# A change to a kernel

A Trainium2 kernel in raw Bass. Each change is traced through the code before it is run; then its result is given, and at the end why.

## The inputs

From the reference program:

~~~python
kernel_name = 'mk_seq_preln_d1_jaxref_r8_92be91'
_drawn_inputs = setup_inputs
def setup_inputs(seed: int=0):
    np.random.seed(seed)
    _w = jnp.asarray
    def _L0_attn_setup():
        import jax, jax.numpy as jnp
        import numpy as np
        B, L, D = (2, 256, 256)
        H, HK = (32, 8)
        HD = D // H
        W = 128
        key = jax.random.key(seed)
        ks = jax.random.split(key, 5)
        s = 1.0 / np.sqrt(D).astype(np.float32)
        return {'x': jax.random.normal(ks[0], (B, L, D), jnp.float32), 'wq': jax.random.normal(ks[1], (D, D), jnp.float32) * s, 'wk': jax.random.normal(ks[2], (D, HK * HD), jnp.float32) * s, 'wv': jax.random.normal(ks[3], (D, HK * HD), jnp.float32) * s, 'wo': jax.random.normal(ks[4], (D, D), jnp.float32) * s}
    _L0_attn_in = _L0_attn_setup()
    def _L0_ffn_setup():
        import jax, jax.numpy as jnp
        import numpy as np
        E, TOPK, H, I, NSH = (8, 2, 256, 640, 2)
        B, S = (2, 128)
        key = jax.random.key(seed)
        ks = jax.random.split(key, 8)
        sc = 0.02
        return {'x': jax.random.normal(ks[0], (B, S, H), dtype=jnp.float32), 'w_router': jax.random.normal(ks[1], (E, H), dtype=jnp.float32), 'wg': jax.random.normal(ks[2], (E, I, H), dtype=jnp.float32) * sc, 'wu': jax.random.normal(ks[3], (E, I, H), dtype=jnp.float32) * sc, 'wd': jax.random.normal(ks[4], (E, H, I), dtype=jnp.float32) * sc, 'sg': jax.random.normal(ks[5], (NSH, I, H), dtype=jnp.float32) * sc, 'su': jax.random.normal(ks[6], (NSH, I, H), dtype=jnp.float32) * sc, 'sd': jax.random.normal(ks[7], (NSH, H, I), dtype=jnp.float32) * sc}
    _L0_ffn_in = _L0_ffn_setup()
    _d = {'L0_attn_x': _L0_attn_in['x'], 'L0_attn_wq': _L0_attn_in['wq'], 'L0_attn_wk': _L0_attn_in['wk'], 'L0_attn_wv': _L0_attn_in['wv'], 'L0_attn_wo': _L0_attn_in['wo'], 'L0_ffn_w_router': _L0_ffn_in['w_router'], 'L0_ffn_wg': _L0_ffn_in['wg'], 'L0_ffn_wu': _L0_ffn_in['wu'], 'L0_ffn_wd': _L0_ffn_in['wd'], 'L0_ffn_sg': _L0_ffn_in['sg'], 'L0_ffn_su': _L0_ffn_in['su'], 'L0_ffn_sd': _L0_ffn_in['sd']}
    _x0 = _d['L0_attn_x']
    _d['L0_attn_x'] = jax.random.normal(jax.random.fold_in(jax.random.key(seed), 1), (2, 1024, 256), dtype=_x0.dtype)
    del _x0
    return _d
def setup_inputs(seed=0):
    import zlib
    import numpy as np
    out = dict(_drawn_inputs(seed))
    spreads = {}
    factors = {'L0_ffn_w_router': 3.41, 'L0_ffn_wg': 2.991, 'L0_ffn_wu': 2.963, 'L0_ffn_wd': 2.961}
    for name, (base, spread) in spreads.items():
        noise = np.random.default_rng([zlib.crc32(name.encode()), seed]).standard_normal(out[name].shape)
        drawn = base * np.exp(spread * noise) if base else spread * noise
        out[name] = jnp.asarray(drawn.astype(out[name].dtype))
    for name, factor in factors.items():
        out[name] = (out[name] * factor).astype(out[name].dtype)
    return out
~~~

## The kernel

This version passes the check below. Parts that the changes do not touch are left out, as marked.

~~~python
from contextlib import ExitStack
import numpy as np
import concourse.bass as bass
from concourse import mybir
P = 128
B, L, D = 2, 1024, 256
T = B * L
NT = T // P
H, KV, HD = 32, 8, 8
REP = H // KV
BAND = 128
E, TOPK, I, NSH = 8, 2, 640, 2
KD = D // P
KI = I // P
NC = 4
CT = T // NC
TPC = CT // P
NG = B * KV
# ... lines 19 to 27 left out
NTILE = TOPK * T // P + E
NSLOT = NTILE * P
ALU = mybir.AluOpType
ACT = mybir.ActivationFunctionType
AX = mybir.AxisListType.X
F32 = mybir.dt.float32
BF16 = mybir.dt.bfloat16
I32 = mybir.dt.int32
U32 = mybir.dt.uint32
ds = bass.ds
QC, KT = L // 512, L // P
UNITS = QC * KT
# ... lines 40 to 43 left out
FIRST = 1
# ... lines 45 to 51 left out
    qc, kt = divmod(u, KT)
# ... lines 53 to 62 left out
def build(nc, x, wq, wk, wv, wo, wr, wexp, wsh, out):
    q_scr = nc.dram_tensor("q_scr", [PARTS, NG, HD, REP * L], BF16).ap()
# ... lines 65 to 72 stand in the diff
            return ctx.enter_context(nc.sbuf_tensor(name, shape, dt))[tuple(slice(None) for _ in shape)]
# ... lines 74 to 80 stand in the diff
        rstd = sb("rstd", [P, TPC])
        wo_sb = sb("wo_sb", [P, KD, D])
        wr_sb = sb("wr_sb", [P, KD, E])
        logits = sb("logits", [P, NT, E])
# ... lines 85 to 96 stand in the diff
        onesb = sb("onesb", [P, P], BF16)
        WEXP = KD * 2 * I + KI * D
        arena = sb("arena", [P, E * WEXP])
        top = [0]
        def carve(n):
            a = arena[:, top[0]:top[0] + n]
            top[0] += n
            assert top[0] <= E * WEXP, top[0]
            return a
        wshare = sb("wshare", [P, NSH, WEXP])
        prob = carve(RING * 512).rearrange("p (c q) -> p c q", c=RING)
        ring_end = top[0]
        top[0] = 0
        xn1 = carve(2 * TPC * D).rearrange("p (s t d) -> p s t d", s=2, d=D)
        x1T = carve(2 * KD * CT).rearrange("p (s k t) -> p s k t", s=2, k=KD)
# ... lines 112 to 127 stand in the diff
        wv_sb = carve(KD * KV * HD).rearrange("p (k n) -> p k n", k=KD)
        vaug = carve(NG * KT * 32).rearrange("p (g t c) -> p g t c", g=NG, t=KT)
# ... lines 130 to 137 stand in the diff
        norms = carve(NC)
        norm = carve(1)
        norm_row = carve(6)
        flag = carve(1).bitcast(I32)
        shift_by = carve(1)
# ... lines 143 to 149 stand in the diff
            n = int(np.prod(shape))
            a = wshare[:, :, :].rearrange("p j n -> p (j n)")[:, top_w[0]:top_w[0] + n]
            top_w[0] += n
            assert top_w[0] <= NSH * WEXP
            return a
        xsb = carve_w(2, D).rearrange("p (s d) -> p s d", s=2)
        xsT = carve_w(2, KD, P).rearrange("p (s k t) -> p s k t", s=2, k=KD)
        gact = carve_w(2, I).rearrange("p (s i) -> p s i", s=2)
# ... lines 158 to 172 stand in the diff
        s_ready, s_free, masked, p_free, acc_free = (sem(n) for n in ("s_ready", "s_free", "masked", "p_free", "acc_free"))
        v_staged = sem("v_staged")
# ... lines 175 to 190 stand in the diff
        a_sq, a_norm, u_norm, u_top, u_root, u_row, u_bias, u_flag = (sem(n) for n in (
            "a_sq", "a_norm", "u_norm", "u_top", "u_root", "u_row", "u_bias", "u_flag"))
# ... lines 193 to 199 stand in the diff
        QK_STORE = 16 * 3
        STACK_IN = 16 * 2 * PARTS
        PAIR_IN = STACK_IN + 16
        block = ctx.enter_context(nc.Block())
        def wait_apart(eng, what, value):
            eng.wait_ge(what, value)
            eng.sem_inc(apart, 1)
        def layernorm(eng, src, dst, base, n0, xn_done, round_):
            n = n0
            for t in range(TPC):
                nc.vector.bn_stats(stats[:, t, :], src(t)).then_inc(dve_step, 1)
                n += 1
            for t in range(TPC):
                wait_apart(eng, dve_step, base + n0 + t + 1)
                nc.vector.bn_aggr(meanvar[:, t, :], stats[:, t, :]).then_inc(dve_step, 1)
                n += 1
            eng.wait_ge(dve_step, base + n)
            nc.vector.tensor_scalar(rstd[:, :], meanvar[:, :, 1], EPS, None, ALU.add).then_inc(ln_var, 1)
# ... lines 218 to 220 left out
            eng.wait_ge(dve_step, base + n)
# ... lines 222 to 227 left out
            last.then_inc(xn_done, 1)
            return n
# ... lines 230 to 236 stand in the diff
                             x[b * L:(b + 1) * L, :].rearrange("(t p) d -> p t d", p=P)).then_inc(x_half[b], 16)
            for dst, w in ((wq_sb, wq), (wk_sb, wk), (wv_sb, wv), (wo_sb, wo), (wr_sb, wr)):
                sp.dma_start(dst, w.rearrange("(k p) n -> p k n", p=P)).then_inc(w_in, 16)
            for j in range(NSH):
                sp.dma_start(wshare[:, j, :], wsh[j]).then_inc(wsh_in, 16)
            sp.wait_ge(zero_ready, 1)
            for n in range(2):
# ... lines 244 to 252 stand in the diff
                    for m in range(3):
                        sp.wait_ge(a_p2, (b * QC + qc) * 3 + m + 1)
                        rows = (q_rows[:, ds(b * (H * HD) + m * P, P), qc * CT:(qc + 1) * CT] if m < 2 else
                                k_scr[:, ds(b * (KV * HD), KV * HD), qc * CT:(qc + 1) * CT])
                        r = P if m < 2 else KV * HD
                        sp.dma_start(rows.rearrange("a r t -> r a t"), parts[0:r, qc, m, :, :]).then_inc(qk_stored[qc], 16)
            for qc in range(QC):
                sp.wait_ge(qk_stored[qc], B * QK_STORE + FIRST)
            sp.wait_ge(shift_stored, 32 + FIRST)
            sp.wait_ge(const, N_CONST)
            def load_stack(n, s, sems):
                for r in range(PARTS):
                    sp.dma_start(qst[r * 24:(r + 1) * 24, s, :, :],
                                 q_scr[:, ds(n, 1)].rearrange("a o d x -> (o a) d x")).then_inc(sems, 16)
# ... lines 267 to 270 left out
            with sp.If(sp.value_load(flag[0:1, 0:1], min_val=0, max_val=1) > 0):
# ... lines 272 to 278 left out
                sp.wait_ge(m_scores, NG * REP * KT + FIRST)
            def load_pair(n, s):
                load_stack(n, s, st_in[s])
                sp.dma_start(qst[ROWS:ROWS + SHIFT_ROWS, s, :, :],
                             shift_scr[ds(n, 1)].rearrange("o a (h t) q -> (o a) h (t q)", h=REP)).then_inc(st_in[s], 16)
            def store_acc(n, qc):
                sp.wait_ge(acc_free, n * QC + (2 + qc + 1))
                for h in range(REP):
                    sp.dma_start(o_scr[qc, ds(n, 1), h, :, :].rearrange("o r t -> (o r) t"),
                                 osb[32 * h:32 * h + 2 * HD, qc, :]).then_inc(o_stored[qc], 16)
# ... lines 289 to 295 left out
                    store_acc(n, 1)
            load_pair(0, 0)
# ... lines 298 to 344 stand in the diff
            def step(ins):
                n[0] += 1
# ... lines 347 to 349 left out
            nc.gpsimd.affine_select(out=ident[:, :], in_=ident[:, :], compare_op=ALU.not_equal, fill=1.0, base=0,
                                    pattern=[[-1, P]], channel_multiplier=1).then_inc(first_const, 1)
            nc.gpsimd.memset(zero[:, :], 0.0).then_inc(zero_ready, 1)
            step(nc.gpsimd.memset(headsum[:, :, :], 1.0))
            for w, rows in enumerate((REP * HD, HD)):
                step(nc.gpsimd.affine_select(out=headsum[:, w, :], in_=headsum[:, w, :], compare_op=ALU.is_ge, fill=0.0,
                                             base=0, pattern=[[-rows, 32]], channel_multiplier=1))
                nc.gpsimd.affine_select(out=headsum[:, w, :], in_=headsum[:, w, :], compare_op=ALU.is_ge, fill=0.0,
                                        base=rows - 1, pattern=[[rows, 32]], channel_multiplier=-1) \
                    .then_inc(first_const, 1)
            step(nc.gpsimd.memset(vaug[:, :, :, :], 0.0))
            nc.gpsimd.memset(vaug[:, :, :, HD:2 * HD], 1.0).then_inc(first_const, 1)
            nc.gpsimd.memset(qst[:, :, :, :].bitcast(F32), 0.0).then_inc(const, 1)
            nc.gpsimd.memset(kst[:, :, :], 1.0).then_inc(const, 1)
            nc.gpsimd.memset(ones_row[:, :], 1.0).then_inc(const, 1)
            step(nc.gpsimd.memset(before[:, :], 1.0))
            nc.gpsimd.affine_select(out=before[:, :], in_=before[:, :], compare_op=ALU.is_gt, fill=0.0, base=0,
                                    pattern=[[1, P]], channel_multiplier=-1).then_inc(const, 1)
# ... lines 368 to 374 stand in the diff
            wide = (2 * KT - 1) * P
            step(nc.gpsimd.memset(bandmask[:, :], MASKED))
            step(nc.gpsimd.affine_select(out=bandmask[:, :], in_=bandmask[:, :], compare_op=ALU.is_gt, fill=0.0,
                                         base=(KT - 1) * P, pattern=[[-1, wide]], channel_multiplier=1))
            nc.gpsimd.affine_select(out=bandmask[:, :], in_=bandmask[:, :], compare_op=ALU.is_ge, fill=0.0,
                                    base=BAND - (KT - 1) * P, pattern=[[1, wide]], channel_multiplier=-1) \
                .then_inc(band_ready, 1)
            with pool.Fori(0, NG) as n_:
                for u in range(UNITS):
                    for qt, own in masked_tiles(u):
                        wait_apart(pool, s_free, n_ * NGR + (2 + last_group(u) + 1))
                        c0 = u * REP % RING
                        ap = prob[:, c0:c0 + REP, qt * P:(qt + 1) * P]
                        last = nc.gpsimd.affine_select(
# ... lines 389 to 415 stand in the diff
            def root(n):
                act.wait_ge(ln_var, n)
# ... lines 418 to 437 left out
            act.sem_inc(p_free, UNITS)
            with act.Fori(0, NG) as n:
                for k, (c, m) in enumerate(GROUPS):
                    back, u = freed_by(k)
                    act.wait_ge(p_free, n * UNITS + (UNITS * (1 - back) + u + 1))
# ... lines 443 to 445 left out
                        bias=shift_by[:, 0:1], scale=SCALE).then_inc(s_free, 1)
            def x2_out(c):
# ... lines 448 to 459 stand in the diff
                        x2_out(c + 1)
            root(NC + 1)
            x2_out(0)
            with act.Fori(0, NC - 1) as c:
# ... lines 464 to 469 stand in the diff
                nc.scalar.copy(xsT[:, p, :, :], ps[:, 7, 0:D].rearrange("p (k t) -> p k t", k=KD)).then_inc(e_xT, 1)
            def gate(j, p):
# ... lines 472 to 482 left out
            gate(NTILE - 1, 1)
        @block.vector
        def _(dve):
# ... lines 486 to 491 stand in the diff
            dve.wait_ge(first_const, N_FIRST)
            with dve.Fori(0, B) as b:
                for qc in range(QC):
# ... lines 495 to 497 left out
                for qc in range(QC):
                    c = b * QC + qc
                    dve.wait_ge(a_v, c + 1)
                    nc.vector.tensor_copy(vaug[:, ds(b * KV, KV), qc * TPC:(qc + 1) * TPC, 0:HD],
                                          ps[:, 5, 0:TPC * KV * HD].rearrange("p (t g d) -> p g t d", t=TPC, g=KV)) \
                        .then_inc(a_vsb, 1)
                    for m in range(3):
                        r = P if m < 2 else KV * HD
                        dve.wait_ge(a_p0, c * 3 + m + 1)
                        nc.vector.tensor_tensor(rem[0:r, qc, m, :], ps[0:r, 2 + m, :], parts[0:r, qc, m, 0, :],
                                                ALU.subtract).then_inc(a_rem, 1)
# ... lines 509 to 534 left out
            base = NC * A_DVE
# ... lines 536 to 557 left out
            def pair_out(g, s, more):
                for qc in range(QC):
                    dve.wait_ge(p_free, g * UNITS + (UNITS + (qc + 1) * KT))
                    dve.wait_ge(o_stored[qc], g * (16 * REP) + FIRST)
                    nc.vector.tensor_copy(osb[:, qc, :], ps[:, 6 + qc, :]).then_inc(acc_free, 1)
                if more:
                    stage_values(g + 2, s)
            stage_values(0, 0)
            stage_values(1, 1)
# ... lines 567 to 574 stand in the diff
            def normalize(c):
                dve.wait_ge(c_in, c * 64 + 64)
                nc.vector.reciprocal(denom, denom).then_inc(dve_step, 1)
                dve.wait_ge(dve_step, c * C_DVE + (first_base + 1))
                nc.vector.tensor_tensor(numer, numer, denom, ALU.mult).then_inc(c_oT, 1)
            def new_rows(c):
                n = 1
                for t in range(TPC):
                    dve.wait_ge(c_proj, c * 2 + (t // 2 + 1 + FIRST))
                    nc.vector.tensor_tensor(x_rows(c, t), x_rows(c, t), ps[:, 6 + t // 2, t % 2 * D:(t % 2 + 1) * D],
# ... lines 585 to 591 stand in the diff
            def xT_copy(c):
                dve.wait_ge(c_tp, c + 1)
                dve.wait_ge(c_xT, c * KD + KD)
                nc.vector.tensor_copy(xTc, ps[:, 6:8, :]).then_inc(c_xTc, 1)
            def logits_out(c):
                dve.wait_ge(c_lg, c + 1)
                nc.vector.tensor_scalar(logits[:, ds(c * TPC, TPC), :],
# ... lines 599 to 613 stand in the diff
                        xT_copy(c + 1)
                    if more and q == 6:
# ... lines 616 to 631 stand in the diff
                count[0] += 1
                ins.then_inc(dve_step, 1)
# ... lines 634 to 640 stand in the diff
                link(nc.vector.tensor_scalar(score, rt[:, 0], 1.0, None, ALU.add))
                link(nc.vector.reciprocal(score, score))
                def best(s, m, one):
# ... lines 644 to 652 left out
                nc.vector.tensor_copy(selb[:, :, :], sel).then_inc(r_sel, 1)
# ... lines 654 to 657 left out
            def place():
                dve.wait_ge(r_rank, 1)
# ... lines 660 to 663 left out
                for sh in (1, 2, 4, 8):
                    link(nc.vector.tensor_copy(scan[1 - a][:, 0:sh], scan[a][:, 0:sh]))
                    link(nc.vector.tensor_tensor(scan[1 - a][:, sh:NT], scan[a][:, sh:NT], scan[a][:, 0:NT - sh], ALU.add))
                    a = 1 - a
                link(nc.vector.tensor_tensor(pre, scan[a], total, ALU.subtract))
# ... lines 669 to 675 stand in the diff
                a = 0
                for sh in (1, 2, 4):
                    link(nc.vector.tensor_copy(ends[1 - a][:, 0:sh], ends[a][:, 0:sh]))
                    link(nc.vector.tensor_tensor(ends[1 - a][:, sh:E], ends[a][:, sh:E], ends[a][:, 0:E - sh], ALU.add))
                    a = 1 - a
                link(nc.vector.tensor_tensor(start, ends[a], ntile, ALU.subtract))
# ... lines 682 to 698 stand in the diff
                                        ps[:, 0:3, :].rearrange("p b n -> p (b n)")[:, I:2 * I], ALU.mult) \
                    .then_inc(e_hid, 1)
            def hT_out(j, p):
# ... lines 702 to 729 stand in the diff
            pe.wait_ge(w_in, 16 * 5)
            with pe.Fori(0, B) as b:
                for qc in range(QC):
# ... lines 733 to 739 left out
                    pe.wait_ge(a_xT, c * KD + KD)
# ... lines 741 to 826 left out
            def project(c):
                pe.wait_ge(c_oT, c + 1)
                pe.wait_ge(c_lsb, c + FIRST)
                for t in range(TPC):
# ... lines 831 to 834 left out
                    if t % 2:
                        last.then_inc(c_proj, 1)
            def transpose_rows(c):
                pe.wait_ge(c_xn, c + 1)
# ... lines 839 to 850 left out
            def ranks():
                pe.wait_ge(r_sel, 1)
# ... lines 853 to 858 stand in the diff
                for half in range(2):
                    for k in range(KD):
                        o = k * 2 * I + half * I + (q % KI) * P
# ... lines 862 to 875 stand in the diff
            def shared(c, more):
                for q in range(STEPS):
                    shared_up(c, q)
                    if more and q == 1:
                        project(c + 1)
# ... lines 881 to 893 stand in the diff
            pe.wait_ge(wsh_in, 16 * NSH)
            with pe.Fori(0, NC - 1) as c:
                shared(c, True)
# ... lines 897 to 904 stand in the diff
                pe.wait_ge(e_in[p], half * 16 + 16)
# ... lines 906 to 908 left out
                last.then_inc(e_tx, 1)
            PIECES = [(n0, min(512, 2 * I - n0)) for n0 in range(0, 2 * I, 512)]
            def routed_up(j, p, e, pieces, done):
                if not done:
                    pe.wait_ge(e_xT, j + 1 + FIRST)
                    pe.wait_ge(e_hid, j + FIRST)
# ... lines 915 to 957 left out
_OUT = ((B, L, D), "float32")
def kernel(**inputs):
# ... lines 960 to 976 left out
    }
# ... lines 978 to 984 stand in the diff
~~~

## The check

Each version is built for the chip and then run in the instruction-level simulator with its race detector on. The run must end, and the outputs must be finite and agree with the reference within bounds. A version can fail by a data race, a semaphore race, a deadlock, NaN or inf, wrong values, a read of memory that it has not written, or a refusal by the build. The simulator fills memory that was never written with NaN and refuses most reads of bytes that still belong to an earlier tile.

## Change 1, to the kernel above

~~~diff
--- before.py
+++ after.py
@@ -65,8 +65,7 @@
     k_scr = nc.dram_tensor("k_scr", [PARTS, NG * HD, L], BF16).ap()
     shift_scr = nc.dram_tensor("shift_scr", [NG, SHIFT_ROWS, REP * KT, P], BF16).ap()
     o_scr = nc.dram_tensor("o_scr", [QC, NG, REP, 2 * HD, CT], F32).ap()
-    slots_in = nc.dram_tensor("slots_in", [NSLOT, D], F32).ap()
-    slots_out = nc.dram_tensor("slots_out", [NSLOT, D], F32).ap()
+    xn_scr = nc.dram_tensor("xn_scr", [T + P, D], F32).ap()
     ctx = ExitStack()
     with ctx:
         def sb(name, shape, dt=F32):
@@ -74,7 +73,7 @@
         def sem(name):
             return ctx.enter_context(nc.semaphore(name))
         xres = sb("xres", [P, NT, D])
-        xn2 = sb("xn2", [P, NT, D])
+        x2T = sb("x2T", [P, KD, T])
         ident = sb("ident", [P, P])
         stats = sb("stats", [P, TPC, 6])
         meanvar = sb("meanvar", [P, TPC, 2])
@@ -85,12 +84,21 @@
         rt = sb("rt", [P, 10, NT, E])
         per_t = sb("per_t", [P, 8, NT])
         per_e = sb("per_e", [P, 6, E])
-        slot_ix = sb("slot_ix", [P, TOPK, NT], I32)
+        from_tile = sb("from_tile", [P, NT, NTILE + 1])
+        token_less_T = sb("token_less_T", [P, NT])
+        slot_w = sb("slot_w", [P, NTILE])
+        slot_from = sb("slot_from", [P, NTILE], I32)
+        slot_to = sb("slot_to", [P, NTILE], I32)
+        slot_f = sb("slot_f", [P, NTILE])
+        row_no = sb("row_no", [P, NTILE])
+        column = sb("column", [P, P])
+        now_from = sb("now_from", [P, 2], I32)
+        now_to = sb("now_to", [P, 2], I32)
         cmp = sb("cmp", [P, NTILE, E])
         tile_ef = sb("tile_ef", [P, NTILE])
         tile_e = sb("tile_e", [P, NTILE], I32)
         steps = sb("steps", [P, NTILE])
-        steps128 = sb("steps128", [P, NT])
+        tile_starts = sb("tile_starts", [P, NTILE + 1])
         prio = sb("prio", [P, NT, E])
         selb = sb("selb", [P, NT, E], BF16)
         before = sb("before", [P, P], BF16)
@@ -112,16 +120,19 @@
         rem = carve(2 * 3 * CT).rearrange("p (s m t) -> p s m t", s=2, m=3)
         parts = carve(2 * 3 * PARTS * CT // 2).bitcast(BF16).rearrange("p (s m a t) -> p s m a t", s=2, m=3, a=PARTS)
         assert top[0] <= ring_end
-        FAR = 4
-        HR = 5
+        FAR = 6
+        HR = 3
         top[0] = FAR * WEXP
         numer = carve(KD * CT).rearrange("p (k t) -> p k t", k=KD)
         denom = carve(KD * CT).rearrange("p (k t) -> p k t", k=KD)
         xnc = carve(TPC * D).rearrange("p (t d) -> p t d", d=D)
         xTc = carve(KD * CT).rearrange("p (k t) -> p k t", k=KD)
-        x2T = carve(KD * T).rearrange("p (k t) -> p k t", k=KD)
         hsh = carve(HR * CT).rearrange("p (s t) -> p s t", s=HR)
         gsh = carve(2 * CT).rearrange("p (s t) -> p s t", s=2)
+        last_hsh = x2T[:, 0, 0:HR * CT].rearrange("p (s t) -> p s t", s=HR)
+        last_gsh = xres[:, 0:TPC, :].rearrange("p t d -> p (t d)").rearrange("p (s t) -> p s t", s=2)
+        pos_hot = xres[:, TPC:3 * TPC, :].rearrange("p t d -> p (t d)").rearrange("p (t q) -> p t q", t=NT)
+        tile_hot = x2T[:, 1, 0:2 * NT * NTILE].rearrange("p (t v j) -> p t v j", t=NT, v=2)
         top[0] = ring_end
         wq_sb = carve(KD * D).rearrange("p (k n) -> p k n", k=KD)
         wk_sb = carve(KD * KV * HD).rearrange("p (k n) -> p k n", k=KD)
@@ -130,8 +141,11 @@
         vst = carve(2 * KT * 32).rearrange("p (s t c) -> p s t c", s=2, t=KT)
         qst = carve(2 * REP * L // 2).bitcast(BF16).rearrange("p (s h q) -> p s h q", s=2, h=REP)
         kst = carve(2 * L // 2).bitcast(BF16).rearrange("p (s k) -> p s k", s=2)
+        assert top[0] <= FAR * WEXP
+        top[0] = FAR * WEXP
         bandmask = carve((2 * KT - 1) * P)
         maxjunk = carve(2 * L).rearrange("p (s k) -> p s k", s=2)
+        assert top[0] >= FAR * WEXP + 2 * KD * CT
         rowmax = carve(REP * KT)
         headsum = carve(2 * 32 // 2).bitcast(BF16).rearrange("p (w c) -> p w c", w=2)
         squares = carve(2 * 3 * CT // 2).bitcast(BF16).rearrange("p (s m t) -> p s m t", s=2, m=3)
@@ -143,7 +157,7 @@
         ones_row = carve(P)
         shift = carve(SHIFT_ROWS * P // 2).bitcast(BF16).rearrange("p (a q) -> p a q", a=SHIFT_ROWS)
         osb = carve(QC * 512).rearrange("p (s q) -> p s q", s=QC)
-        zero = carve(4 * D)
+        zero = carve(D)
         wall = arena[:, :].rearrange("p (e n) -> p e n", e=E)
         top_w = [0]
         def carve_w(*shape):
@@ -158,15 +172,13 @@
         hid = carve_w(2, I).rearrange("p (s i) -> p s i", s=2)
         hidT = carve_w(2, KI, P).rearrange("p (s k t) -> p s k t", s=2, k=KI)
         ysb = carve_w(2, D).rearrange("p (s d) -> p s d", s=2)
-        GS = 4
-        ygat = carve_w(GS, TOPK, D).rearrange("p (s k d) -> p s k d", s=GS, k=TOPK)
         ps = ctx.enter_context(nc.psum_tensor("ps", [P, 8, 512], F32))[:, :, :]
         w_in, const = sem("w_in"), sem("const")
         dve_step, pool_step = sem("dve_step"), sem("pool_step")
         a_xn, a_tp, a_xT, a_proj, a_v, a_vsb = (sem(n) for n in ("a_xn", "a_tp", "a_xT", "a_proj", "a_v", "a_vsb"))
         a_p0, a_rem, a_p1, a_p2 = (sem(n) for n in ("a_p0", "a_rem", "a_p1", "a_p2"))
         qk_stored = [sem("qk_stored0"), sem("qk_stored1")]
-        zeroed, shift_stored = sem("zeroed"), sem("shift_stored")
+        shift_stored = sem("shift_stored")
         m_in, m_scores, m_free, m_t, m_shift = (sem(n) for n in ("m_in", "m_scores", "m_free", "m_t", "m_shift"))
         m_step = sem("m_step")
         st_in = [sem("st_in0"), sem("st_in1")]
@@ -175,16 +187,15 @@
         o_stored = [sem("o_stored0"), sem("o_stored1")]
         c_in, c_oT, c_proj, c_xn, c_kept, c_tp = (sem(n) for n in ("c_in", "c_oT", "c_proj", "c_xn", "c_kept", "c_tp"))
         c_xT, c_xTc, c_lg, c_lsb = (sem(n) for n in ("c_xT", "c_xTc", "c_lg", "c_lsb"))
-        r_exp, r_sel, r_rank, r_slots, r_tiles, scattered = (sem(n) for n in (
-            "r_exp", "r_sel", "r_rank", "r_slots", "r_tiles", "scattered"))
+        r_exp, r_sel, r_rank, r_hot, r_table, r_tiles, r_index = (sem(n) for n in (
+            "r_exp", "r_sel", "r_rank", "r_hot", "r_table", "r_tiles", "r_index"))
         wsh_in, wexp_lo, wexp_hi = sem("wsh_in"), sem("wexp_lo"), sem("wexp_hi")
         s_gu, s_act, s_hid, s_down, s_out = (sem(n) for n in ("s_gu", "s_act", "s_hid", "s_down", "s_out"))
         e_in = [sem("e_in0"), sem("e_in1")]
         e_tx, e_xT, e_gu, e_act, e_hid, e_th, e_hT, e_mm, e_y = (sem(n) for n in (
             "e_tx", "e_xT", "e_gu", "e_act", "e_hid", "e_th", "e_hT", "e_mm", "e_y"))
-        e_stored = [sem("e_stored0"), sem("e_stored1")]
-        y_in = [sem(f"y_in{s}") for s in range(GS)]
-        y_used, out_stored = sem("y_used"), sem("out_stored")
+        row_out = [sem(f"row_out{c}") for c in range(NC)]
+        e_added, y_free, now_ix, padded = sem("e_added"), sem("y_free"), sem("now_ix"), sem("padded")
         apart = sem("apart")
         ln_var, ln_sd = sem("ln_var"), sem("ln_sd")
         first_const, zero_ready, x_half = sem("first_const"), sem("zero_ready"), [sem("x_half0"), sem("x_half1")]
@@ -193,7 +204,7 @@
         u_shift, u_step, a_normax = sem("u_shift"), sem("u_step"), sem("a_normax")
         band_ready = sem("band_ready")
         N_FIRST = 5
-        N_CONST = 8
+        N_CONST = 11
         A_LN = 2 * TPC + 1 + TPC - 1
         A_DVE = A_LN
         C_DVE = 1 + TPC + 2 * TPC + 1 + TPC - 1
@@ -230,7 +241,7 @@
         @block.sync
         def _(sp):
             for one in (*qk_stored, m_scores, shift_stored, *o_stored, c_proj, c_kept, m_shift, s_hid, s_out, e_xT,
-                        e_hid, e_hT, e_y, *e_stored, a_vsb, a_normax, c_lsb):
+                        e_hid, e_hT, e_y, a_vsb, a_normax, c_lsb):
                 sp.sem_inc(one, FIRST)
             for b in range(B):
                 sp.dma_start(xres[:, b * KT:(b + 1) * KT, :],
@@ -244,9 +255,8 @@
                 sp.dma_start(shift_scr[n * 8:(n + 1) * 8].rearrange("n a r q -> (n a r) q")
                              .rearrange("(p x) q -> p (x q)", p=P),
                              zero.bitcast(BF16)[:, 0:512]).then_inc(shift_stored, 16)
-            for n in range(NTILE // 4):
-                sp.dma_start(slots_in[4 * P * n:4 * P * (n + 1), :].rearrange("(t p) d -> p t d", p=P),
-                             zero.rearrange("p (t d) -> p t d", d=D)).then_inc(zeroed, 16)
+            for rows in (xn_scr, out):
+                sp.dma_start(rows[T:T + P, :], zero).then_inc(padded, 16)
             q_rows = q_scr.rearrange("a n d (h l) -> a (n d h) l", l=L)
             with sp.Fori(0, B) as b:
                 for qc in range(QC):
@@ -298,47 +308,38 @@
             load_pair(1, 1)
             with sp.Fori(0, NG // 2 - 1) as it:
                 pair_io(it, False)
+            def load_sums(c):
+                b, qc = divmod(c, QC)
+                for k in range(KD):
+                    for part, dst in ((0, numer), (1, denom)):
+                        n0 = b * KV + k * (KV // 2)
+                        sp.dma_start(dst[:, k, :], o_scr[qc, n0:n0 + KV // 2, :, part * HD:(part + 1) * HD, :]
+                                     .rearrange("n h d t -> (n h) d t")).then_inc(c_in, 16)
+            sp.wait_ge(o_stored[0], 16 * REP * KV + FIRST)
+            load_sums(0)
             pair_io(NG // 2 - 1, True)
+            for c in range(1, NC):
+                b, qc = divmod(c, QC)
+                sp.wait_ge(o_stored[qc], 16 * REP * KV * (b + 1) + FIRST)
+                sp.wait_ge(c_proj, c * 2 + FIRST)
+                load_sums(c)
+            sp.wait_ge(p_free, (NG + 1) * UNITS)
             for qc in range(QC):
                 sp.wait_ge(o_stored[qc], 16 * REP * NG + FIRST)
-            sp.wait_ge(p_free, (NG + 1) * UNITS)
-            with sp.Fori(0, B) as b:
-                for qc in range(QC):
-                    c = b * QC + qc
-                    sp.wait_ge(c_proj, c * 2 + FIRST)
-                    for k in range(KD):
-                        for part, dst in ((0, numer), (1, denom)):
-                            sp.dma_start(dst[:, k, :], o_scr[qc, ds(b * KV + k * (KV // 2), KV // 2), :,
-                                                             part * HD:(part + 1) * HD, :]
-                                         .rearrange("n h d t -> (n h) d t")).then_inc(c_in, 16)
             for e in range(FAR):
                 sp.dma_start(wall[:, e, :], wexp[e]).then_inc(wexp_lo, 16)
-            sp.wait_ge(s_down, NC)
-            sp.wait_ge(c_kept, NC + FIRST)
+            def store_rows(c):
+                sp.wait_ge(s_out, c * TPC + TPC + FIRST)
+                sp.dma_start(out[c * CT:(c + 1) * CT, :].rearrange("(t p) d -> p t d", p=P),
+                             xres[:, c * TPC:(c + 1) * TPC, :]).then_inc(row_out[c], 16)
+            for c in range(NC - 1):
+                store_rows(c)
+            sp.wait_ge(c_lsb, NC + FIRST)
+            sp.wait_ge(c_kept, 16 * NC + FIRST)
             for e in range(FAR, E):
                 sp.dma_start(wall[:, e, :], wexp[e]).then_inc(wexp_hi, 16)
-            sp.wait_ge(scattered, 16 * TOPK * NT)
-            def load_tile(j, p):
-                sp.dma_start(xsb[:, p, :], slots_in[ds(j * P, P), :]).then_inc(e_in[p], 16)
-            def store_tile(j, p):
-                sp.wait_ge(e_y, j + 1 + FIRST)
-                sp.dma_start(slots_out[ds(j * P, P), :], ysb[:, p, :]).then_inc(e_stored[p], 16)
-            load_tile(0, 0)
-            load_tile(1, 1)
-            with sp.Fori(0, NTILE // 2 - 1) as i:
-                for p in range(2):
-                    j = i * 2 + p
-                    sp.wait_ge(e_tx, j + 1)
-                    load_tile(j + 2, p)
-                    store_tile(j, p)
-            store_tile(NTILE - 2, 0)
-            store_tile(NTILE - 1, 1)
-            for p in range(2):
-                sp.wait_ge(e_stored[p], 16 * NTILE // 2 + FIRST)
-            for t in range(NT):
-                sp.wait_ge(y_used, t + 1)
-                sp.dma_start(out[t * P:(t + 1) * P, :], xres[:, t, :]).then_inc(out_stored, 16)
-            sp.wait_ge(out_stored, 16 * NT)
+            store_rows(NC - 1)
+            sp.wait_ge(e_added, 16 * NTILE)
         @block.gpsimd
         def _(pool):
             n = [0]
@@ -368,7 +369,13 @@
             nc.gpsimd.memset(onesb[:, :], 1.0).then_inc(const, 1)
             nc.gpsimd.iota(steps[:, :], [[1, NTILE]], base=0, channel_multiplier=0,
                            allow_small_or_imprecise_dtypes=True).then_inc(const, 1)
-            nc.gpsimd.iota(steps128[:, :], [[P, NT]], base=0, channel_multiplier=0,
+            nc.gpsimd.iota(row_no[:, :], [[0, NTILE]], base=0, channel_multiplier=1,
+                           allow_small_or_imprecise_dtypes=True).then_inc(const, 1)
+            nc.gpsimd.iota(column[:, :], [[1, P]], base=0, channel_multiplier=0,
+                           allow_small_or_imprecise_dtypes=True).then_inc(const, 1)
+            nc.gpsimd.iota(token_less_T[:, :], [[P, NT]], base=-T, channel_multiplier=1,
+                           allow_small_or_imprecise_dtypes=True).then_inc(const, 1)
+            nc.gpsimd.iota(tile_starts[:, :], [[P, NTILE + 1]], base=0, channel_multiplier=0,
                            allow_small_or_imprecise_dtypes=True).then_inc(const, 1)
             nc.gpsimd.iota(prio[:, :, :], [[0, NT], [-1, E]], base=E, channel_multiplier=0,
                            allow_small_or_imprecise_dtypes=True).then_inc(const, 1)
@@ -389,27 +396,38 @@
                             out=ap, in_=ap, compare_op=ALU.is_ge if own else ALU.is_gt, fill=0.0, base=0,
                             pattern=[[0, REP], [-1 if own else 1, P]], channel_multiplier=1 if own else -1)
                         last.then_inc(masked, 1)
-            with pool.Fori(0, NC) as c:
-                pool.wait_ge(c_xn, c + 1)
-                nc.gpsimd.tensor_copy(xn2[:, ds(c * TPC, TPC), :], xnc).then_inc(c_kept, 1)
-            pool.wait_ge(c_kept, NC + FIRST)
-            pool.wait_ge(zeroed, 16 * NTILE // 4)
-            pool.wait_ge(r_slots, TOPK)
-            for k in range(TOPK):
-                for t in range(NT):
-                    nc.gpsimd.indirect_dma_start(
-                        out=slots_in, out_offset=bass.IndirectOffsetOnAxis(ap=slot_ix[:, k, t:t + 1].bitcast(U32), axis=0),
-                        in_=xn2[:, t, :], in_offset=None).then_inc(scattered, 16)
-            for p in range(2):
-                pool.wait_ge(e_stored[p], 16 * NTILE // 2 + FIRST)
-            for t in range(NT):
-                if t >= GS:
-                    pool.wait_ge(y_used, t - GS + 1)
-                for k in range(TOPK):
-                    nc.gpsimd.indirect_dma_start(
-                        out=ygat[:, t % GS, k, :], out_offset=None, in_=slots_out,
-                        in_offset=bass.IndirectOffsetOnAxis(ap=slot_ix[:, k, t:t + 1].bitcast(U32), axis=0)) \
-                        .then_inc(y_in[t % GS], 16)
+            def stage(dst, src, n):
+                nc.gpsimd.tensor_copy(dst, src).then_inc(now_ix, 1)
+                wait_apart(pool, now_ix, n)
+            def gather(j, p, n):
+                stage(now_from[:, p:p + 1], slot_from[:, ds(j, 1)], n)
+                nc.gpsimd.indirect_dma_start(
+                    out=xsb[:, p, :], out_offset=None, in_=xn_scr,
+                    in_offset=bass.IndirectOffsetOnAxis(ap=now_from[:, p:p + 1].bitcast(U32), axis=0)).then_inc(e_in[p], 16)
+            def add(j, p, n):
+                pool.wait_ge(e_y, j + 1 + FIRST)
+                stage(now_to[:, p:p + 1], slot_to[:, ds(j, 1)], n)
+                nc.gpsimd.indirect_dma_start(
+                    out=out, in_=ysb[:, p, :], in_offset=None, compute_op=ALU.add,
+                    out_offset=bass.IndirectOffsetOnAxis(ap=now_to[:, p:p + 1].bitcast(U32), axis=0)).then_inc(e_added, 16)
+                pool.wait_ge(e_added, j * 16 + 16)
+                pool.sem_inc(y_free, 1)
+            pool.wait_ge(c_kept, 16 * NC + FIRST)
+            pool.wait_ge(padded, 32)
+            pool.wait_ge(r_index, 2)
+            pool.wait_ge(s_down, NC)
+            gather(0, 0, 1)
+            gather(1, 1, 2)
+            for c in range(NC):
+                pool.wait_ge(row_out[c], 16)
+            with pool.Fori(0, NTILE // 2 - 1) as i:
+                for p in range(2):
+                    j = i * 2 + p
+                    pool.wait_ge(e_tx, j + 1)
+                    gather(j + 2, p, i * 4 + (p * 2 + 3))
+                    add(j, p, i * 4 + (p * 2 + 4))
+            add(NTILE - 2, 0, NTILE * 2 - 1)
+            add(NTILE - 1, 1, NTILE * 2)
         @block.scalar
         def _(act):
             act.sem_inc(s_free, 2)
@@ -448,12 +466,14 @@
                 act.wait_ge(c_tp, c + 1)
                 for k in range(KD):
                     nc.scalar.copy(x2T[:, k, ds(c * CT, CT)], ps[:, 6 + k, :]).then_inc(c_xT, 1)
+                act.dma_start(xn_scr[ds(c * CT, CT), :].rearrange("(t p) d -> p t d", p=P), xnc).then_inc(c_kept, 16)
             STEPS = NSH * KI
             def shared(c, more):
                 for q in range(STEPS):
                     act.wait_ge(s_gu, c * STEPS + (q + 1))
                     act.wait_ge(s_hid, c * STEPS + max(q - 1, 0) + FIRST)
-                    nc.scalar.activation(gsh[:, q % 2, :], ps[:, 2 * (q % 2), :], ACT.Silu).then_inc(s_act, 1)
+                    nc.scalar.activation((gsh if more else last_gsh)[:, q % 2, :], ps[:, 2 * (q % 2), :],
+                                         ACT.Silu).then_inc(s_act, 1)
                     if more and q == 1:
                         root(c + (NC + 2))
                     if more and q == 4:
@@ -464,6 +484,7 @@
                 shared(c, True)
             act.wait_ge(c_lsb, NC + FIRST)
             nc.scalar.activation(rt[:, 0, :, :], logits[:, :, :], ACT.Exp, scale=-1.0).then_inc(r_exp, 1)
+            act.wait_ge(row_out[0], 16)
             shared(NC - 1, False)
             def xT_out(j, p):
                 act.wait_ge(e_tx, j + 1)
@@ -486,6 +507,7 @@
             dve.sem_inc(m_free, 2)
             dve.sem_inc(a_p1, 3)
             dve.sem_inc(acc_free, 2)
+            dve.sem_inc(y_free, 2)
             nc.vector.memset(squares[KV * HD:P, :, 2, :], 0.0).then_inc(first_const, 1)
             dve.wait_ge(x_half[0], 16)
             dve.wait_ge(x_half[1], 16)
@@ -567,8 +589,6 @@
             with dve.Fori(0, NG // 2 - 1) as it:
                 for s in range(2):
                     pair_out(it * 2 + s, s, True)
-            for s in range(2):
-                pair_out(NG - 2 + s, s, False)
             def x_rows(c, t):
                 return xres[:, ds(c * TPC + t, 1), :].rearrange("p o d -> p (o d)")
             first_base = base
@@ -585,7 +605,7 @@
                                             ALU.add).then_inc(dve_step, 1)
                     n += 1
                 dve.wait_ge(dve_step, c * C_DVE + (first_base + n))
-                wait_apart(dve, c_kept, c + FIRST)
+                wait_apart(dve, c_kept, c * 16 + FIRST)
                 n = layernorm(dve, lambda t: x_rows(c, t), lambda t: xnc[:, t, :], c * C_DVE + first_base, n, c_xn,
                               c + (NC + 1))
                 assert n == C_DVE, (n, C_DVE)
@@ -599,15 +619,15 @@
                                         ps[:, 6, 0:TPC * E].rearrange("p (t e) -> p t e", t=TPC), LEAST, None,
                                         ALU.max).then_inc(c_lsb, 1)
             STEPS = NSH * KI
-            def shared(c, more, select, place):
+            def shared(c, more, select=None, place=None, slot_rows=None, slot_table=None):
                 if more:
                     normalize(c + 1)
                 else:
                     select()
                 for q in range(STEPS):
                     dve.wait_ge(s_act, c * STEPS + (q + 1))
-                    nc.vector.tensor_tensor(hsh[:, q % HR, :], gsh[:, q % 2, :], ps[:, 2 * (q % 2) + 1, :], ALU.mult) \
-                        .then_inc(s_hid, 1)
+                    nc.vector.tensor_tensor((hsh if more else last_hsh)[:, q % HR, :], (gsh if more else last_gsh)[:, q % 2, :],
+                                            ps[:, 2 * (q % 2) + 1, :], ALU.mult).then_inc(s_hid, 1)
                     if more and q == 1:
                         new_rows(c + 1)
                     if more and q == 4:
@@ -616,16 +636,22 @@
                         logits_out(c + 1)
                     if not more and q == 1:
                         place()
+                    if not more and q in (2, 3):
+                        slot_rows(q - 2)
+                    if not more and q == 5:
+                        slot_table()
                 dve.wait_ge(s_down, c + 1)
                 for t in range(TPC):
                     nc.vector.tensor_tensor(x_rows(c, t), x_rows(c, t), ps[:, 4 + t // 2, t % 2 * D:(t % 2 + 1) * D],
                                             ALU.add).then_inc(s_out, 1)
             normalize(0)
+            for s in range(2):
+                pair_out(NG - 2 + s, s, False)
             new_rows(0)
             xT_copy(0)
             logits_out(0)
             with dve.Fori(0, NC - 1) as c:
-                shared(c, True, None, None)
+                shared(c, True)
             base += NC * C_DVE
             count = [base]
             def link(ins):
@@ -634,7 +660,7 @@
                 dve.wait_ge(dve_step, count[0])
             score, eq, first, second, s2, sel, pre = (rt[:, i] for i in range(1, 8))
             scan = [rt[:, 8], rt[:, 9]]
-            m1, m2, top, wsum, w1, w2, slotf = (per_t[:, i] for i in range(7))
+            m1, m2, top, wsum, w1, w2, slot0, slot1 = (per_t[:, i] for i in range(8))
             over = lambda v: v.unsqueeze(2).to_broadcast([P, NT, E])
             def select():
                 dve.wait_ge(r_exp, 1)
@@ -669,7 +695,7 @@
                 ntile, end0, end1, start = (per_e[:, i] for i in range(4))
                 link(nc.vector.tensor_tensor(cmp[:, 0:NT, :].rearrange("p k e -> p e k"),
                                              scan[a][:, NT - 1].unsqueeze(2).to_broadcast([P, E, NT]),
-                                             steps128[:, :].unsqueeze(1).to_broadcast([P, E, NT]), ALU.is_gt))
+                                             tile_starts[:, 0:NT].unsqueeze(1).to_broadcast([P, E, NT]), ALU.is_gt))
                 link(nc.vector.reduce_sum(ntile, cmp[:, 0:NT, :].rearrange("p k e -> p e k"), AX))
                 link(nc.vector.tensor_copy(end0, ntile))
                 ends = [end0, end1]
@@ -682,17 +708,43 @@
                 link(nc.vector.tensor_scalar(start, start, float(P), None, ALU.mult))
                 link(nc.vector.tensor_tensor(pre, pre, start.unsqueeze(1).to_broadcast([P, NT, E]), ALU.add))
                 link(nc.vector.tensor_tensor(pre, pre, rank, ALU.add))
-                for k, one in enumerate((first, second)):
+                for slot, one in ((slot0, first), (slot1, second)):
                     link(nc.vector.tensor_tensor(eq, pre, one, ALU.mult))
-                    link(nc.vector.reduce_sum(slotf, eq, AX))
-                    nc.vector.tensor_copy(slot_ix[:, k, :], slotf).then_inc(r_slots, 1)
-                    dve.wait_ge(r_slots, k + 1)
+                    link(nc.vector.reduce_sum(slot, eq, AX))
                 link(nc.vector.tensor_tensor(cmp[:, :, :], ends[a].unsqueeze(1).to_broadcast([P, NTILE, E]),
                                              steps[:, :].unsqueeze(2).to_broadcast([P, NTILE, E]), ALU.is_le))
                 link(nc.vector.reduce_sum(tile_ef[:, :], cmp[:, :, :], AX))
                 link(nc.vector.tensor_scalar(tile_ef[:, :], tile_ef[:, :], float(E - 1), None, ALU.min))
                 nc.vector.tensor_copy(tile_e[:, :], tile_ef[:, :]).then_inc(r_tiles, 1)
-            shared(NC - 1, False, select, place)
+            def slot_rows(k):
+                slot, w, tiles = (slot0, slot1)[k], (w1, w2)[k], wsum
+                over_tiles = lambda v, n: v.unsqueeze(2).to_broadcast([P, NT, n])
+                if k:
+                    dve.wait_ge(r_table, 1)
+                else:
+                    dve.wait_ge(row_out[1], 16)
+                    dve.wait_ge(row_out[2], 16)
+                link(nc.vector.tensor_tensor(from_tile[:, :, :], over_tiles(slot, NTILE + 1),
+                                             tile_starts[:, :].unsqueeze(1).to_broadcast([P, NT, NTILE + 1]), ALU.is_ge))
+                link(nc.vector.reduce_sum(tiles, from_tile[:, :, 1:], AX))
+                link(nc.vector.scalar_tensor_tensor(out=slot, in0=tiles, scalar=-float(P), in1=slot, op0=ALU.mult, op1=ALU.add))
+                link(nc.vector.tensor_tensor(tile_hot[:, :, 1, :], from_tile[:, :, 0:NTILE], from_tile[:, :, 1:],
+                                             ALU.subtract))
+                nc.vector.tensor_tensor(pos_hot, column[:, :].unsqueeze(1).to_broadcast([P, NT, P]),
+                                        slot.unsqueeze(2).to_broadcast([P, NT, P]), ALU.is_equal).then_inc(r_hot, 1)
+                link(nc.vector.tensor_tensor(tile_hot[:, :, 0, :], tile_hot[:, :, 1, :], over_tiles(token_less_T[:, :], NTILE),
+                                             ALU.mult))
+                nc.vector.tensor_tensor(tile_hot[:, :, 1, :], tile_hot[:, :, 1, :], over_tiles(w, NTILE), ALU.mult) \
+                    .then_inc(r_hot, 1)
+            def slot_table():
+                dve.wait_ge(r_table, TOPK)
+                link(nc.vector.tensor_copy(slot_w[:, :], ps[:, 6, NTILE:2 * NTILE]))
+                link(nc.vector.tensor_scalar(slot_f[:, :], ps[:, 6, 0:NTILE], 0.0, None, ALU.is_equal))
+                link(nc.vector.tensor_tensor(slot_f[:, :], slot_f[:, :], row_no[:, :], ALU.mult))
+                link(nc.vector.tensor_tensor(slot_f[:, :], slot_f[:, :], ps[:, 6, 0:NTILE], ALU.add))
+                nc.vector.tensor_scalar(slot_to[:, :], slot_f[:, :], float(T), None, ALU.add).then_inc(r_index, 1)
+                nc.vector.tensor_scalar(slot_from[:, :], ps[:, 6, 0:NTILE], float(T), None, ALU.add).then_inc(r_index, 1)
+            shared(NC - 1, False, select, place, slot_rows, slot_table)
             def up(j, p):
                 dve.wait_ge(e_act, j + 1)
                 nc.vector.tensor_tensor(hid[:, p, :], gact[:, p, :],
@@ -702,28 +754,22 @@
                 dve.wait_ge(e_th, j + 1)
                 nc.vector.tensor_copy(hidT[:, p, :, :].rearrange("p k t -> p (k t)"),
                                       ps[:, 4:6, :].rearrange("p b n -> p (b n)")[:, 0:I]).then_inc(e_hT, 1)
-            def y_out(j, p, half):
+            def y_out(j, p):
                 dve.wait_ge(e_mm, j + 1)
-                dve.wait_ge(e_stored[p], half * 16 + FIRST)
-                nc.vector.tensor_copy(ysb[:, p, :], ps[:, 6, 0:D]).then_inc(e_y, 1)
+                wait_apart(dve, y_free, j + 1)
+                nc.vector.tensor_scalar(ysb[:, p, :], ps[:, 6, 0:D], slot_w[:, ds(j, 1)], None, ALU.mult).then_inc(e_y, 1)
             up(0, 0)
             with dve.Fori(0, NTILE // 2 - 1) as i:
                 for p in range(2):
                     j = i * 2 + p
                     hT_out(j, p)
                     up(j + 1, 1 - p)
-                    y_out(j, p, i)
+                    y_out(j, p)
             hT_out(NTILE - 2, 0)
             up(NTILE - 1, 1)
-            y_out(NTILE - 2, 0, NTILE // 2 - 1)
+            y_out(NTILE - 2, 0)
             hT_out(NTILE - 1, 1)
-            y_out(NTILE - 1, 1, NTILE // 2 - 1)
-            for t in range(NT):
-                dve.wait_ge(y_in[t % GS], 16 * TOPK * (t // GS + 1))
-                link(nc.vector.scalar_tensor_tensor(out=xres[:, t, :], in0=ygat[:, t % GS, 0, :], scalar=w1[:, t:t + 1],
-                                                    in1=xres[:, t, :], op0=ALU.mult, op1=ALU.add))
-                nc.vector.scalar_tensor_tensor(out=xres[:, t, :], in0=ygat[:, t % GS, 1, :], scalar=w2[:, t:t + 1],
-                                               in1=xres[:, t, :], op0=ALU.mult, op1=ALU.add).then_inc(y_used, 1)
+            y_out(NTILE - 1, 1)
         @block.tensor
         def _(pe):
             pe.wait_ge(first_const, N_FIRST)
@@ -853,6 +899,12 @@
                 sel = selb[:, :, :].rearrange("p t e -> p (t e)")
                 nc.tensor.matmul(ps[:, 6, 0:NT * E], before[:, :], sel, start=True, stop=True)
                 nc.tensor.matmul(ps[:, 7, 0:NT * E], onesb[:, :], sel, start=True, stop=True).then_inc(r_rank, 1)
+            def slot_products(k):
+                for t in range(NT):
+                    last = nc.tensor.matmul(ps[:, 6, 0:2 * NTILE], pos_hot[:, t, :],
+                                            tile_hot[:, t, :, :].rearrange("p v j -> p (v j)"),
+                                            start=(k == 0 and t == 0), stop=(k == TOPK - 1 and t == NT - 1))
+                last.then_inc(r_table, 1)
             STEPS = NSH * KI
             def shared_up(c, q):
                 pe.wait_ge(s_hid, c * STEPS + max(q - 1, 0) + FIRST)
@@ -862,14 +914,14 @@
                         last = nc.tensor.matmul(ps[:, 2 * (q % 2) + half, :], wshare[:, q // KI, o:o + P],
                                                 x2T[:, k, ds(c * CT, CT)], start=(k == 0), stop=(k == KD - 1))
                 last.then_inc(s_gu, 1)
-            def shared_down(c, q):
+            def shared_down(c, q, more):
                 if q == 0:
                     pe.wait_ge(s_out, c * TPC + FIRST)
                 pe.wait_ge(s_hid, c * STEPS + (q + 1) + FIRST)
                 o = KD * 2 * I + (q % KI) * D
                 for t in range(TPC):
                     last = nc.tensor.matmul(ps[:, 4 + t // 2, t % 2 * D:(t % 2 + 1) * D],
-                                            hsh[:, q % HR, t * P:(t + 1) * P], wshare[:, q // KI, o:o + D],
+                                            (hsh if more else last_hsh)[:, q % HR, t * P:(t + 1) * P], wshare[:, q // KI, o:o + D],
                                             start=(q == 0 and t % 2 == 0), stop=(q == STEPS - 1), skip_group_check=True)
                 if q == STEPS - 1:
                     last.then_inc(s_down, 1)
@@ -881,13 +933,16 @@
                     if not more and q == 1:
                         ranks()
                     if q >= 2:
-                        shared_down(c, q - 2)
+                        shared_down(c, q - 2, more)
+                    if not more and q in (3, 4):
+                        pe.wait_ge(r_hot, (q - 2) * 2)
+                        slot_products(q - 3)
                     if more and q == 4:
                         transpose_rows(c + 1)
                     if more and q == 6:
                         router(c + 1)
-                shared_down(c, STEPS - 2)
-                shared_down(c, STEPS - 1)
+                shared_down(c, STEPS - 2, more)
+                shared_down(c, STEPS - 1, more)
             project(0)
             transpose_rows(0)
             router(0)
@@ -897,8 +952,8 @@
             shared(NC - 1, False)
             pe.wait_ge(s_out, NC * TPC + FIRST)
             pe.wait_ge(r_tiles, 1)
-            pe.wait_ge(wexp_lo, 16 * 4)
-            pe.wait_ge(wexp_hi, 16 * 4)
+            pe.wait_ge(wexp_lo, 16 * FAR)
+            pe.wait_ge(wexp_hi, 16 * (E - FAR))
             def expert(j):
                 return pe.value_load(tile_e[0:1, ds(j, 1)], min_val=0, max_val=E - 1)
             def routed_xT(j, p, half):
@@ -978,7 +1033,7 @@
     arrays = {k: np.ascontiguousarray(v) for k, v in arrays.items()}
     nc = bacc.Bacc("TRN2", target_bir_lowering=False, num_devices=1)
     args = [nc.dram_tensor(k, v.shape, mybir.dt.from_np(v.dtype), kind="ExternalInput").ap() for k, v in arrays.items()]
-    args.append(nc.dram_tensor("out", (T, D), F32, kind="ExternalOutput").ap())
+    args.append(nc.dram_tensor("out", (T + P, D), F32, kind="ExternalOutput").ap())
     build(nc, *args)
     r = run_bass_kernel_spmd(nc, [arrays], core_ids=[0])
-    return r.results[0]["out"].reshape(_OUT[0])
+    return r.results[0]["out"][:T].reshape(_OUT[0])
~~~

### Trace

1. Hunks in order.
- DRAM: `slots_in`/`slots_out` go, `xn_scr` [T+P, D] arrives.
- SBUF: `xn2` goes, `x2T` becomes its own tensor; slot tables are added.
- Arena: FAR 4→6, HR 5→3; `last_hsh`, `last_gsh`, `pos_hot`, `tile_hot` alias `x2T`/`xres`; `bandmask` onward restarts at FAR*WEXP; `zero` shrinks to D; `ygat` goes from `wshare`.
- Semaphores: `row_out`, `e_added`, `y_free`, `now_ix`, `padded`, `r_hot`, `r_table`, `r_index` are new; N_CONST 8→11; `c_kept` now counts 16 per chunk.
- Sync: padding DMAs, early `load_sums(0)`, `store_rows`, changed expert loads.
- GpSimd: three more iotas, gather and accumulate-add.
- Scalar: `xn_scr` store, `last_gsh`.
- Vector: last two `pair_out` moved after `normalize(0)`; `slot_rows`, `slot_table`, scaled `y_out`.
- Tensor: `slot_products`, `last_hsh`, FAR waits. Host: `out` gains P rows.

2. Does SBUF fit? NTILE = 2*2048/128+8 = 40, WEXP = 2560+1280 = 3840. Arena 122880 B, `wshare` 30720, `xres` and `x2T` 16384 each: 186368. The small tensors add about 16.3 KB, giving about 202.7 KB against roughly 213 KB (208 KiB). It fits.

3. Do the carve asserts hold? The lower carves span wq 512, wk 128, wv 128, vaug 4096, vst 512, qst 4096, kst 1024 = 10496 above `ring_end`. `xn1`, `x1T`, `rem`, `parts` (PARTS = 3) need 11776, so RING is at least 23. The old layout could not have fitted 28, so for REP-sized steps RING = 24: 12288+10496 = 22784 ≤ 23040. From 23040: bandmask ends 24960, maxjunk 27008, which is ≥ 25088. Asserts hold.

4. Do iotas match N_CONST? `steps128` is replaced by `row_no`, `column`, `token_less_T`, `tile_starts`: net +3, so 8+3 = 11.

5. Are the new aliases ordered? `last_gsh` covers `xres` tiles 0–3 and the Scalar engine waits `row_out[0]`; `pos_hot` covers tiles 4–11 and `slot_rows(0)` waits `row_out[1]` and `row_out[2]`. `last_hsh` uses columns 0–1535 of `x2T[:,0]`; chunk 3 reads 1536–2047. `tile_hot` uses 0–1279 of k=1. All are disjoint from the chunk still in use.

6. Is the slot table sound? `token - T` is nonzero for a real token and 0 for an empty slot; adding T yields row T, the padding. `slot_to` adds the partition for empties, so T..T+127 are distinct. The second pass waits `r_table` ≥ 1 before rewriting `tile_hot`. Bank 6 holds 2*40 columns, begun by one start=True. The accumulating DMAs are serialised by `e_added` ≥ j*16+16, as the Trainium skill's DMA page asks of accumulates on the same bytes. This closes.

7. What does the moved `pair_out` lose? The old Vector order was final `pair_out` for groups 14 and 15, then `normalize(0)`, whose `then_inc(c_oT, 1)` released the Tensor engine. The new order is `normalize(0)` first, then `for s in range(2): pair_out(NG - 2 + s, s, False)`.

`normalize(0)` waits `c_in` ≥ 64, supplied by `load_sums(0)`. That needs `o_stored[0]` ≥ 16*4*8+1 = 513, meaning groups 0–7, and Sync issues it before the last `pair_io`. So `c_oT` = 1 requires neither copy of group 15.

8. Who then protects banks 6 and 7? `pair_out` reads them: `tensor_copy(osb[:, qc, :], ps[:, 6 + qc, :])`. `project(0)` fills them: `new_rows` consumes `ps[:, 6 + t // 2, ...]`, t = 0..3, banks 6 and 7. The visible waits of `project(0)` are `c_oT` ≥ 1 and `c_lsb` ≥ 0+FIRST = 1, which Sync sets at the start.

First trip: groups 0 and 1 are copied in the Vector loop, and later Tensor accumulations are paced by `acc_free`. Middle: group 8's copy precedes `normalize(0)`, as do all copies through 13. Last: group 15 finishes on the Tensor engine and raises `p_free`; Vector then waits for `p_free` ≥ 15*16+16+(qc+1)*8 and copies. The Tensor engine's next work is `project(0)`, already permitted by `c_oT`. The copy of bank 7 has no visible edge to the first projection write there, nor does bank 6's.

9. Could another wait close it? `c_lsb` is preset. `acc_free` for the last group would close it if waited on after the attention loop, but the attention lines are left out and the printed `project` lines show no such wait. The old order needed none, because `c_oT` came after the copies. The Trainium skill's PSUM page says hardware does not arbitrate a TensorE write against a VectorE read of one bank and quadrant; it raises a collision and the reader mostly gets wrong data.

10. Is there a second consequence of the move? `osb` now sits at 27008+32+32+1536+13+128+128 = 28877 to 29901 (SHIFT_ROWS = 2 from the 512-column zero store). `gsh` sits at 23040+4*1024+1536 = 28672 to 29696. Group 15's store DMA reads `osb`; the Scalar engine writes `gsh` at q = 0 of shared chunk 0 after `s_gu`. That chain comes from Vector, Tensor and Scalar work; nothing in it waits for group 15's `o_stored`. Sync waits for it only at `load_sums(2)`, behind `c_proj` ≥ 5. The old `gsh` ended at 27136, below the old `osb` at 28621. This pair is unordered as well, though a long chain separates it in time.

11. Remaining places: `gather` waits `s_down` = 4 before reusing `wshare` bytes, and `y_out` waits `y_free` against `j+1` with two preset. Both close.

12. Ranking: the bank 6/7 conflict between `project(0)` and the last `pair_out` follows on the printed waits in every schedule, and the `osb`/`gsh` overlap stands independently. Overwritten sums would give wrong values too, but the race detector should object first. The forecast is a data race, with the unseen attention waits as residual doubt on the first fault only.

Verdict before the run: it fails with a data race (chance of passing: 10 in 100).

### Result

The version failed with a data race.

~~~text
RaceCondition: Single-core race (core 0)
WRITE(arena) without proper synchronization with prior op READ(arena) that updates o_stored0 to 977, but this WRITE only waited on o_stored0 >= 961. The prior op is SDMA packets on HWDGE queue of SP (qSPDynamicHW) engines 0,1,2,3,4,5,6,7,8,9,10,11,12,13,14,15 (#261 on engine 0).
Prior Instruction I-426 :  SP DMACopy wait:S[acc_free]>=33 out=[dt.float32@o_scr_set+491520:[[512, 16], [1, 512]]] in=[dt.float32@arena_set+28877:[[30720, 16], [1, 512]]] queue=qSPDynamicHW mode=Copy oob_is_err=True cce_op=AluOpType.bypass single_packet=False ant_dge_precooked=True  update:S[o_stored0]+=16
Current Instruction I-953 : ACT Activation wait:S[s_hid]>=R[Activation_tmp_949] out=[dt.float32@arena_set+28672:[[30720, 128], [1, 512]]] in=[dt.float32@ps_set:[[4096, 128], [1, 512]], 0, 1, 0] func=ActivationFunctionType.Silu  update:S[s_act]++1
~~~

## Trying a fix

Step 10 found it: I-426 stores `osb` at 28877 for group 15, raising `o_stored0` from 961 to 977, while I-953 writes `gsh` at 28672. The Scalar engine must await both final counts, 1025. The `wexp_hi` loads overwrite `zero` without Sync awaiting `padded`; a wait for it is added too.

~~~diff
--- before.py
+++ after.py
@@ -335,4 +335,5 @@
             for c in range(NC - 1):
                 store_rows(c)
+            sp.wait_ge(padded, 32)
             sp.wait_ge(c_lsb, NC + FIRST)
             sp.wait_ge(c_kept, 16 * NC + FIRST)
@@ -481,4 +482,6 @@
             root(NC + 1)
             x2_out(0)
+            for qc in range(QC):
+                act.wait_ge(o_stored[qc], 16 * REP * NG + FIRST)
             with act.Fori(0, NC - 1) as c:
                 shared(c, True)
~~~

All 16 groups give 64 increments each plus one preset, so 1025 covers every read of both `osb` halves before the first `gsh` write. Group 15's stores need only Vector copies that precede `new_rows(0)`, so no cycle arises. The layout is unchanged. `project(0)` came before I-953 without a report, so a left-out wait likely guards banks 6 and 7. Later faults in the new slot tables or accumulate-add may still be hidden. Chance of passing: 77 in 100.

The patched version passed the check.

The patched version passed; it was not run on a chip. The Scalar wait cures the fault, giving up any overlap of the last stores with chunk 0's first Silu. "must await" is too strong: disjoint addresses would serve as well. The `padded` wait concerns `zero`, which DMAs of Sync's own queue both read and overwrite; within one ring a later write already follows an earlier read. The guard on banks 6 and 7 was a guess at left-out lines.

## Why change 1 failed

The deciding rule shows in the message, and the Trainium skill's DMA page agrees: a count short of a DMA's full completion count does not show that the DMA has finished with its bytes. Before the change two things protected the pair: `gsh` ended at 27136, below `osb` at 28621, and every sums load followed the final `o_stored` counts. A chip has the same missing edge, but a long chain of work separates the two accesses, so harm there is unclear.

The trace in hindsight. Step 12, resting on steps 8 and 9, ranks banks 6 and 7 first, but the patched version adds no wait before `project(0)` and passes.

Step 12, "follows on the printed waits in every schedule": false; the check reports no race there in the patched version. What orders the banks is probably in left-out attention lines, on which step 9 also rested.

Step 10 holds the real fault, and its ranges recount correctly.

Step 10, "only at `load_sums(2)`, behind `c_proj` ≥ 5": false; `o_stored[0]` ≥ 1025 is waited before `c_proj` ≥ 5 and after `c_proj` ≥ 3.

The result settles the overlap that step 12 placed second; the patched version orders it with waits and leaves the addresses as they were.

To carry over. When a change moves carved buffers or lets later work start before the last stores complete, recompute the overlapping address ranges. Check that each writer is ordered after every store that reads its bytes; for a compute engine, its chain of waits must carry a full completion count that covers that store, not the count of the store before.
